# Re-ordered step schedule around the late table halves and batch transposes, with the layer 1 ReLU split into two steps per tile

A Trainium2 kernel in raw Bass, reviewed for correctness before it was run.

## The reference

~~~python
import numpy as np
import jax
import jax.numpy as jnp
def _softmax(x, axis=-1):
    return jax.nn.softmax(x, axis=axis)
def _gelu(x):
    return jax.nn.gelu(x, approximate=True)
def _silu(x):
    return jax.nn.silu(x)
def _sigmoid(x):
    return jax.nn.sigmoid(x)
def _layernorm(x, axis=-1, eps=1e-05):
    m = jnp.mean(x, axis=axis, keepdims=True)
    v = jnp.var(x, axis=axis, keepdims=True)
    return (x - m) / jnp.sqrt(v + eps)
def _scatter_add(tgt, idx, src, axis=0):
    return tgt.at[idx].add(src)
def _segment_sum(src, seg, n):
    return jax.ops.segment_sum(src, seg, n)
kernel_name = 'mk_dlrm_tower_d1_rec_r8_502266'
def setup_inputs(seed: int=0):
    np.random.seed(seed)
    _w = jnp.asarray
    def _rec_inputs():
        import jax
        import jax.numpy as jnp
        _tk = jax.random.key(seed)
        ids = jnp.stack([jax.random.randint(jax.random.fold_in(_tk, 200 + f), (512,), 0, v, jnp.int32) for f, v in enumerate([1000, 12500, 1250, 1000, 1000, 1000, 125000, 1000, 1250, 12500, 1250, 1000, 12500, 12500, 12500, 1000, 12500, 1000, 1000, 1000, 12500, 1000, 1250, 1250, 1250, 1250])], axis=1)
        tbl_0 = 0.05 * jax.random.normal(jax.random.fold_in(_tk, 500 + 0), (1000, 128), jnp.float32)
        tbl_1 = 0.05 * jax.random.normal(jax.random.fold_in(_tk, 500 + 1), (12500, 128), jnp.float32)
        tbl_2 = 0.05 * jax.random.normal(jax.random.fold_in(_tk, 500 + 2), (1250, 128), jnp.float32)
        tbl_3 = 0.05 * jax.random.normal(jax.random.fold_in(_tk, 500 + 3), (1000, 128), jnp.float32)
        tbl_4 = 0.05 * jax.random.normal(jax.random.fold_in(_tk, 500 + 4), (1000, 128), jnp.float32)
        tbl_5 = 0.05 * jax.random.normal(jax.random.fold_in(_tk, 500 + 5), (1000, 128), jnp.float32)
        tbl_6 = 0.05 * jax.random.normal(jax.random.fold_in(_tk, 500 + 6), (125000, 128), jnp.float32)
        tbl_7 = 0.05 * jax.random.normal(jax.random.fold_in(_tk, 500 + 7), (1000, 128), jnp.float32)
        tbl_8 = 0.05 * jax.random.normal(jax.random.fold_in(_tk, 500 + 8), (1250, 128), jnp.float32)
        tbl_9 = 0.05 * jax.random.normal(jax.random.fold_in(_tk, 500 + 9), (12500, 128), jnp.float32)
        tbl_10 = 0.05 * jax.random.normal(jax.random.fold_in(_tk, 500 + 10), (1250, 128), jnp.float32)
        tbl_11 = 0.05 * jax.random.normal(jax.random.fold_in(_tk, 500 + 11), (1000, 128), jnp.float32)
        tbl_12 = 0.05 * jax.random.normal(jax.random.fold_in(_tk, 500 + 12), (12500, 128), jnp.float32)
        tbl_13 = 0.05 * jax.random.normal(jax.random.fold_in(_tk, 500 + 13), (12500, 128), jnp.float32)
        tbl_14 = 0.05 * jax.random.normal(jax.random.fold_in(_tk, 500 + 14), (12500, 128), jnp.float32)
        tbl_15 = 0.05 * jax.random.normal(jax.random.fold_in(_tk, 500 + 15), (1000, 128), jnp.float32)
        tbl_16 = 0.05 * jax.random.normal(jax.random.fold_in(_tk, 500 + 16), (12500, 128), jnp.float32)
        tbl_17 = 0.05 * jax.random.normal(jax.random.fold_in(_tk, 500 + 17), (1000, 128), jnp.float32)
        tbl_18 = 0.05 * jax.random.normal(jax.random.fold_in(_tk, 500 + 18), (1000, 128), jnp.float32)
        tbl_19 = 0.05 * jax.random.normal(jax.random.fold_in(_tk, 500 + 19), (1000, 128), jnp.float32)
        tbl_20 = 0.05 * jax.random.normal(jax.random.fold_in(_tk, 500 + 20), (12500, 128), jnp.float32)
        tbl_21 = 0.05 * jax.random.normal(jax.random.fold_in(_tk, 500 + 21), (1000, 128), jnp.float32)
        tbl_22 = 0.05 * jax.random.normal(jax.random.fold_in(_tk, 500 + 22), (1250, 128), jnp.float32)
        tbl_23 = 0.05 * jax.random.normal(jax.random.fold_in(_tk, 500 + 23), (1250, 128), jnp.float32)
        tbl_24 = 0.05 * jax.random.normal(jax.random.fold_in(_tk, 500 + 24), (1250, 128), jnp.float32)
        tbl_25 = 0.05 * jax.random.normal(jax.random.fold_in(_tk, 500 + 25), (1250, 128), jnp.float32)
        _rk = jax.random.fold_in(_tk, 7)
        r_dense_features = -0.000520686 + 1.00062 * jax.random.normal(jax.random.fold_in(_rk, 101), (512, 128), jnp.float32)
        W_top1 = 0.0405887 * jax.random.normal(jax.random.fold_in(_tk, 801), (607, 512), jnp.float32)
        W_top2 = 0.0441942 * jax.random.normal(jax.random.fold_in(_tk, 802), (512, 256), jnp.float32)
        W_top3 = 0.0625 * jax.random.normal(jax.random.fold_in(_tk, 803), (256, 1), jnp.float32)
        b_top1 = jnp.zeros((512,), jnp.float32)
        b_top2 = jnp.zeros((256,), jnp.float32)
        return (r_dense_features, ids, tbl_0, tbl_1, tbl_2, tbl_3, tbl_4, tbl_5, tbl_6, tbl_7, tbl_8, tbl_9, tbl_10, tbl_11, tbl_12, tbl_13, tbl_14, tbl_15, tbl_16, tbl_17, tbl_18, tbl_19, tbl_20, tbl_21, tbl_22, tbl_23, tbl_24, tbl_25, W_top1, b_top1, W_top2, b_top2, W_top3)
    r_dense_features, ids, tbl_0, tbl_1, tbl_2, tbl_3, tbl_4, tbl_5, tbl_6, tbl_7, tbl_8, tbl_9, tbl_10, tbl_11, tbl_12, tbl_13, tbl_14, tbl_15, tbl_16, tbl_17, tbl_18, tbl_19, tbl_20, tbl_21, tbl_22, tbl_23, tbl_24, tbl_25, W_top1, b_top1, W_top2, b_top2, W_top3 = _rec_inputs()
    def _L0_rec_setup():
        import jax, jax.numpy as jnp
        import numpy as np
        B, F, D = (2048, 26, 128)
        key = jax.random.key(seed)
        k1, k2 = jax.random.split(key)
        dense_features = jax.random.normal(k1, (B, D), dtype=jnp.float32)
        sparse_values = jax.random.normal(k2, (B, F, D), dtype=jnp.float32)
        return {'dense_features': dense_features, 'sparse_values': sparse_values}
    _L0_rec_all = _L0_rec_setup()
    _L0_rec_in = {k: v for k, v in _L0_rec_all.items() if k in ()}
    del _L0_rec_all
    return {'r_dense_features': r_dense_features, 'ids': ids, 'tbl_0': tbl_0, 'tbl_1': tbl_1, 'tbl_2': tbl_2, 'tbl_3': tbl_3, 'tbl_4': tbl_4, 'tbl_5': tbl_5, 'tbl_6': tbl_6, 'tbl_7': tbl_7, 'tbl_8': tbl_8, 'tbl_9': tbl_9, 'tbl_10': tbl_10, 'tbl_11': tbl_11, 'tbl_12': tbl_12, 'tbl_13': tbl_13, 'tbl_14': tbl_14, 'tbl_15': tbl_15, 'tbl_16': tbl_16, 'tbl_17': tbl_17, 'tbl_18': tbl_18, 'tbl_19': tbl_19, 'tbl_20': tbl_20, 'tbl_21': tbl_21, 'tbl_22': tbl_22, 'tbl_23': tbl_23, 'tbl_24': tbl_24, 'tbl_25': tbl_25, 'W_top1': W_top1, 'b_top1': b_top1, 'W_top2': W_top2, 'b_top2': b_top2, 'W_top3': W_top3}
def reference(r_dense_features, ids, tbl_0, tbl_1, tbl_2, tbl_3, tbl_4, tbl_5, tbl_6, tbl_7, tbl_8, tbl_9, tbl_10, tbl_11, tbl_12, tbl_13, tbl_14, tbl_15, tbl_16, tbl_17, tbl_18, tbl_19, tbl_20, tbl_21, tbl_22, tbl_23, tbl_24, tbl_25, W_top1, b_top1, W_top2, b_top2, W_top3):
    import jax
    import jax.numpy as jnp
    def _L0_rec_ref(dense_features, sparse_values):
        import jax, jax.numpy as jnp
        import numpy as np
        B, F, D = (2048, 26, 128)
        sd = jnp.einsum('bfd,bd->bf', sparse_values, dense_features)
        ss = jnp.einsum('bfd,bgd->bfg', sparse_values, sparse_values)
        iu, ju = jnp.triu_indices(F, k=1)
        pairs = ss[:, iu, ju]
        return jnp.concatenate([dense_features, sd, pairs], axis=1)
    e = jnp.stack([tbl_0[ids[:, 0]], tbl_1[ids[:, 1]], tbl_2[ids[:, 2]], tbl_3[ids[:, 3]], tbl_4[ids[:, 4]], tbl_5[ids[:, 5]], tbl_6[ids[:, 6]], tbl_7[ids[:, 7]], tbl_8[ids[:, 8]], tbl_9[ids[:, 9]], tbl_10[ids[:, 10]], tbl_11[ids[:, 11]], tbl_12[ids[:, 12]], tbl_13[ids[:, 13]], tbl_14[ids[:, 14]], tbl_15[ids[:, 15]], tbl_16[ids[:, 16]], tbl_17[ids[:, 17]], tbl_18[ids[:, 18]], tbl_19[ids[:, 19]], tbl_20[ids[:, 20]], tbl_21[ids[:, 21]], tbl_22[ids[:, 22]], tbl_23[ids[:, 23]], tbl_24[ids[:, 24]], tbl_25[ids[:, 25]]], axis=1)
    z = _L0_rec_ref(r_dense_features, e)
    z = z.reshape(z.shape[0], -1)
    h = jnp.concatenate([z, r_dense_features], axis=1)
    h = jnp.maximum(h @ W_top1 + b_top1, 0.0)
    h = jnp.maximum(h @ W_top2 + b_top2, 0.0)
    y = h @ W_top3
    return y
_drawn_inputs = setup_inputs
def setup_inputs(seed=0):
    import zlib
    import numpy as np
    out = dict(_drawn_inputs(seed))
    spreads = {'b_top1': (0.0, 0.1), 'b_top2': (0.0, 0.1)}
    factors = {}
    for name, (base, spread) in spreads.items():
        noise = np.random.default_rng([zlib.crc32(name.encode()), seed]).standard_normal(out[name].shape)
        drawn = base * np.exp(spread * noise) if base else spread * noise
        out[name] = jnp.asarray(drawn.astype(out[name].dtype))
    for name, factor in factors.items():
        out[name] = (out[name] * factor).astype(out[name].dtype)
    return out
~~~

## The kernel before

This version passed the check below.

~~~python
import itertools
from contextlib import ExitStack
import concourse.bass as bass
from concourse import mybir
BATCH = 512
FEATURES = 26
DIM = 128
TILE = 128
TILES = BATCH // TILE
HIDDEN1 = 512
HIDDEN2 = 256
SLOT_PITCH = 32
ONEHOT_TABLES = [0, 3, 4, 2, 5, 7, 11, 15, 17, 18, 19, 21]
ONEHOT_ROWS = [1250 if f in (2, 8, 10, 22, 23, 24, 25) else 1000 for f in ONEHOT_TABLES]
ROW_PARTS = 125
CHUNKS = [rows // ROW_PARTS for rows in ONEHOT_ROWS]
ROW_PIECES = [(0, 112), (112, ROW_PARTS)]
ID_ROWS = 32
IDS_AHEAD = 3
STAGES = 3
TABLE_BUFFERS = STAGES
STAGE_CHUNKS = [max(CHUNKS[s::STAGES]) for s in range(STAGES)]
ID_BUFFERS = 3
SLOTS = FEATURES + 1
GATHERED_TABLES = [f for f in range(FEATURES) if f not in ONEHOT_TABLES]
N_ONEHOT = len(ONEHOT_TABLES)
N_GATHERED = len(GATHERED_TABLES)
DENSE_SLOT = N_ONEHOT
FIRST_GATHERED_SLOT = N_ONEHOT + 1
SLOT_FEATURE = ONEHOT_TABLES + [FEATURES] + GATHERED_TABLES
PAIR_CHUNKS = 4
BIAS_ROW = SLOTS
FULL_COPIES = [(0, 0, 4, 1), (1, 0, 23, 1), (2, 0, 8, 1), (3, 0, 0, 1)]
PAIR_COPIES = [(q, c, a, step, PAIR_CHUNKS, SLOTS if q == 0 else SLOT_PITCH) for q, c, a, step in FULL_COPIES]
PAIR_COPIES += [(1, 0, 8, 1, 4, 12), (2, 0, 19, 3, 1, 23), (0, 0, 16, 1, 3, 18), (2, 1, 20, 1, 3, 22)]
PAIR_COPIES += [(3, 0, 12, 1, 4, 16), (2, 0, 3, 1, 4, 8), (0, 0, 0, 2, 2, 3)]
def dlrm_tower(nc, gather_ids, onehot_ids, spread, tables, dense_t, w_pairs, w_dense, small, w2, identity,
               out):
    F32, I32 = mybir.dt.float32, mybir.dt.int32
    F16, F32R = mybir.dt.float16, mybir.dt.float32r
    ALU, ACT = mybir.AluOpType, mybir.ActivationFunctionType
    BATCH_T = 4
    BATCHES = -(-N_GATHERED // BATCH_T)
    BATCH_SIZE = [min(BATCH_T, N_GATHERED - BATCH_T * b) for b in range(BATCHES)]
    QUARTER = TILE // 4
    GATHERS_AHEAD, GATHERS_PER_TABLE = 4, 3
    LATER_GATHERS = GATHERS_AHEAD + GATHERS_PER_TABLE * (N_ONEHOT + 1)
    HELD_BY_DOTS = {37: 1, 44: 2, 51: 3}
    WARMING = 29
    WARMING_BETWEEN = 6
    CHUNKS1 = HIDDEN1 // 128
    CHUNKS2 = HIDDEN2 // 128
    ctx = ExitStack()
    with ctx:
        def sb(name, shape, dt=F32):
            return ctx.enter_context(nc.sbuf_tensor(name, shape, dt))
        def pb(name, shape):
            return ctx.enter_context(nc.psum_tensor(name, shape, F32))
        def sem(name):
            return ctx.enter_context(nc.semaphore(name))
        gather_idx = sb("gather_idx", [128, TILES, N_GATHERED], I32)
        rows = sb("rows", [128, 2, N_GATHERED, DIM])
        embT = sb("embT", [128, BATCH, SLOT_PITCH])
        pairs = sb("pairs", [128, 2, PAIR_CHUNKS, TILE])
        ident = sb("ident", [128, 128])
        ids_i = sb("ids_i", [ID_ROWS, BATCH], I32)
        ids_f = sb("ids_f", [128, BATCH], F16)
        spread_f = sb("spread_f", [128, N_ONEHOT * ROW_PARTS], F16)
        ids_h = sb("ids_h", [ROW_PARTS, ID_BUFFERS, BATCH], F16)
        warmed = sb("warmed", [128, 128], F16)
        zeros = sb("zeros", [128, 128], F16)
        table = [sb(f"table{i}", [ROW_PARTS, n, DIM]) for i, n in enumerate(STAGE_CHUNKS)]
        high = [sb(f"high{i}", [ROW_PARTS, n, DIM], F32R) for i, n in enumerate(STAGE_CHUNKS)]
        low = [sb(f"low{i}", [ROW_PARTS, n, DIM], F32R) for i, n in enumerate(STAGE_CHUNKS)]
        onehot = [sb(f"onehot{i}", [ROW_PARTS, n, BATCH], F32R) for i, n in enumerate(STAGE_CHUNKS)]
        denseT = sb("denseT", [128, BATCH])
        wp = sb("wp", [128, PAIR_CHUNKS, HIDDEN1])
        wd = sb("wd", [128, 2, HIDDEN1])
        w2s = sb("w2s", [128, CHUNKS1, HIDDEN2])
        smalls = sb("smalls", [128, 2 * CHUNKS2])
        b2s, w3s = smalls[:, 0:CHUNKS2], smalls[:, CHUNKS2:2 * CHUNKS2]
        y = wd[0:1, 1, :]
        h1 = sb("h1", [128, 2, CHUNKS1, TILE])
        h2 = sb("h2", [128, 2, CHUNKS2, TILE])
        turned = pb("turned", [128, BATCH_T, TILE])
        dots = pb("dots", [128, QUARTER, 2 * SLOT_PITCH])
        hidden = [pb(f"hidden{i}", [128, CHUNKS1, TILE]) for i in range(2)]
        last_layers = pb("last_layers", [128, 512])
        HALF_BATCH = BATCH // 2
        banks = [dots[:, 8 * i:8 * (i + 1), :].rearrange("p a b -> p (a b)") for i in range(4)]
        relative = banks[2:4]
        selected = [banks[0], banks[1], hidden[0].rearrange("p a b -> p (a b)")]
        late = {N_ONEHOT - 2: last_layers[:, 0:HALF_BATCH],
                N_ONEHOT - 1: hidden[1][:, 0:2, :].rearrange("p a b -> p (a b)")}
        def hidden_block(t, m):
            if t == TILES - 1 and m >= CHUNKS1 // 2:
                return turned[:, m, :]
            return hidden[t % 2][:, m, :]
        gather_ids_loaded = sem("gather_ids_loaded")
        ident_loaded = sem("ident_loaded")
        spread_loaded = sem("spread_loaded")
        onehot_ids_loaded = sem("onehot_ids_loaded")
        first_loaded = [sem(f"first_loaded{i}") for i in range(2)]
        table_loaded = [sem(f"table_loaded{i}") for i in range(TABLE_BUFFERS)]
        mlp_loaded = sem("mlp_loaded")
        dense_loaded = sem("dense_loaded")
        gathered = [[sem(f"gathered{i}_{b}") for b in range(BATCHES)] for i in range(2)]
        zeros_ready = sem("zeros_ready")
        ids_padded = sem("ids_padded")
        spread_padded = sem("spread_padded")
        ids_converted = sem("ids_converted")
        ids_spread = sem("ids_spread")
        ids_relative = sem("ids_relative")
        high_ready = sem("high_ready")
        low_ready = sem("low_ready")
        onehot_ready = sem("onehot_ready")
        table_selected = sem("table_selected")
        table_placed = sem("table_placed")
        dense_placed = sem("dense_placed")
        weights_added = sem("weights_added")
        transposed = sem("transposed")
        batch_placed = [sem("batch_placed_act"), sem("batch_placed_dve")]
        pairs_filled = sem("pairs_filled")
        pads_zeroed = sem("pads_zeroed")
        dots_done = sem("dots_done")
        pairs_copied = [sem("pairs_copied_act"), sem("pairs_copied_dve")]
        layer1_done = sem("layer1_done")
        h1_ready = sem("h1_ready")
        layer2_done = sem("layer2_done")
        h2_ready = [sem("h2_ready_act"), sem("h2_ready_dve")]
        layer3_done = sem("layer3_done")
        y_ready = sem("y_ready")
        stored = sem("stored")
        def half(i):
            return CHUNKS[i] // 2
        def parts(i):
            return [(0, half(i)), (half(i), CHUNKS[i])] if i == 0 else [(0, CHUNKS[i])]
        def onehots_to(i, chunk):
            return sum(CHUNKS[0:i]) + chunk + 1
        def highs_to(i, chunk):
            return sum(len(parts(n)) for n in range(i)) + sum(first <= chunk for first, _ in parts(i))
        def lows_to(i, chunk):
            return 2 * i + 1 + chunk // half(i)
        def loads_of(i):
            return i // TABLE_BUFFERS + (i % TABLE_BUFFERS > 0)
        NAMES = {"T": "table", "D": "dots", "C": "copies", "B": "batch", "P": "dense", "L": "layer1", "R": "relu1",
                 "M": "layer2", "H": "relu2", "Y": "layer3", "V": "result", "A": "late half"}
        STEPS = [(NAMES[w[0]], *map(int, w[1:].split("."))) for w in """
            T0 T1 B0.0 T2 T3 B0.1 T4 B0.2 T5 B0.3 T6 B1.0 T7 B1.1 T8 B1.2 T9 B1.3 T10.0 T11.0 B2.0
            D0 C0.0 T10.1 T10.2 T10.3 T10.4 A10 T11.1 T11.2 T11.3 T11.4 C0.1 P0 B2.1 B2.2 A11
            D1 C1.0 B2.3 L0.0 L0.1 R0 C1.1 P1 B3.0 M0 H0
            D2 Y0 C2.0 V0 B3.1 L1.0 L1.1 R1 C2.1 P2 B3.2 M1 H1 B3.3
            D3 Y1 C3.0 V1 L2.0 L2.1 R2 C3.1 P3 M2 H2
            L3.0 Y2 V2 L3.1 R3 M3 H3 Y3 V3""".split()]
        PLACERS = [0, 0, 0, 0, 0, 0, 0, 0, 0, 0, 1, 1, 1, 1, 0, 1]
        BATCHES_BEFORE_LATE = 9
        BATCH_BANKS = "TLTLTLTLTTLTTTTD"
        BEFORE_LATE = BATCH_BANKS.rindex("L", 0, BATCHES_BEFORE_LATE)
        LAST_IN_L = BATCH_BANKS.rindex("L")
        def batch_no(t, b):
            return t * BATCHES + b
        def batch_placer(n):
            return PLACERS[n]
        def placed_by(engine, n):
            return sum(batch_placer(b) == engine for b in range(n))
        MLP_LOADS = [(smalls[:, :], small), (wd[:, :, :], w_dense), (w2s[:, :, :], w2)]
        MLP_LOADS += [(wp[:, c:last, :], w_pairs[:, c:last, :]) for c, last in ((0, 2), (2, PAIR_CHUNKS))]
        MLP_LOADED = 16 * len(MLP_LOADS)
        block = ctx.enter_context(nc.Block())
        @block.sync
        def _(sp):
            def load_rows(i, first, last, done):
                rows_of_part = tables[ONEHOT_TABLES[i]][:, :].rearrange("(p c) d -> p c d", c=CHUNKS[i])
                for a, b in ROW_PIECES:
                    sp.dma_start(table[i % TABLE_BUFFERS][a:b, first:last, :], rows_of_part[a:b, first:last, :]
                                 ).then_inc(done, 16)
            def load_table(i):
                if i >= TABLE_BUFFERS:
                    sp.wait_ge(low_ready, lows_to(i - TABLE_BUFFERS, CHUNKS[i - TABLE_BUFFERS] - 1))
                load_rows(i, 0, CHUNKS[i], table_loaded[i % TABLE_BUFFERS])
            def load_weights(n):
                dst, src = MLP_LOADS[n]
                sp.dma_start(dst, src).then_inc(mlp_loaded, 16)
            sp.dma_start(gather_idx[:, :, :], gather_ids).then_inc(gather_ids_loaded, 16)
            sp.dma_start(spread_f[0:ID_ROWS, :], spread).then_inc(spread_loaded, 16)
            for n, (first, last) in enumerate(parts(0)):
                load_rows(0, first, last, first_loaded[n])
            load_table(1)
            load_table(2)
            sp.dma_start(ident[:, :], identity).then_inc(ident_loaded, 16)
            load_table(3)
            load_table(4)
            sp.dma_start(denseT[:, :], dense_t).then_inc(dense_loaded, 16)
            load_table(5)
            for i in range(6, N_ONEHOT):
                load_table(i)
                if i - 6 < len(MLP_LOADS):
                    load_weights(i - 6)
            sp.wait_ge(y_ready, TILES)
            sp.dma_start(out, y).then_inc(stored, 16)
            sp.wait_ge(stored, 16)
        @block.gpsimd
        def _(pool):
            for start, end in ((ID_ROWS, 64), (64, 128)):
                nc.gpsimd.memset(spread_f[start:end, :], 0.0).then_inc(spread_padded, 1)
            pool.wait_ge(gather_ids_loaded, 16)
            for t in range(TILES):
                for n in range(N_GATHERED):
                    b = n // BATCH_T
                    k = t * N_GATHERED + n
                    if GATHERS_AHEAD + GATHERS_PER_TABLE <= k < LATER_GATHERS:
                        pool.wait_ge(table_selected, (k - GATHERS_AHEAD) // GATHERS_PER_TABLE)
                    if k in HELD_BY_DOTS:
                        pool.wait_ge(dots_done, HELD_BY_DOTS[k])
                    if t >= 2 and n % BATCH_T == 0:
                        pool.wait_ge(transposed, batch_no(t - 2, b) + 1)
                    pool.indirect_dma_start(
                        out=rows[:, t % 2, n, :], out_offset=None, in_=tables[GATHERED_TABLES[n]][:, :],
                        in_offset=bass.IndirectOffsetOnAxis(ap=gather_idx[:, t, n:n + 1], axis=0),
                    ).then_inc(gathered[t % 2][b], 16)
        def transposes_of(n):
            bank = {"L": last_layers[:, :], "D": banks[0]}.get(BATCH_BANKS[n])
            return turned if bank is None else bank.rearrange("p (a b) -> p a b", a=BATCH_T)
        def place_batch(eng, copy, engine, t, b):
            eng.wait_ge(transposed, batch_no(t, b) + 1)
            n, s = BATCH_SIZE[b], FIRST_GATHERED_SLOT + BATCH_T * b
            copy(embT[:, t * TILE:(t + 1) * TILE, s:s + n].rearrange("p b s -> p s b"),
                 transposes_of(batch_no(t, b))[:, 0:n, :]).then_inc(batch_placed[engine], 1)
        COPIES = [[(j, copy) for j in quarters for copy in PAIR_COPIES[0:4]] +
                  [(j, copy) for copy in PAIR_COPIES[4:] for j in quarters] for quarters in ((0, 1), (2, 3))]
        ALL = 2 * len(PAIR_COPIES)
        def copy_dots(eng, copy, engine, t, i):
            if i == 0:
                eng.wait_ge(dots_done, t + 1)
                if t == 0:
                    eng.wait_ge(pairs_filled, 1)
                if t >= 2:
                    eng.wait_ge(layer1_done, 2 * (t - 1))
            for n in range(ALL * i // 2, ALL * (i + 1) // 2):
                j, (q, c, column, step, columns, height) = COPIES[engine][n]
                first = SLOTS * (j % 2) + column
                source = dots[32 * j:32 * j + height, :, first:first + step * (columns - 1) + 1:step]
                under = [k for k in range(n) if COPIES[engine][k][0] == j and COPIES[engine][k][1][0] == q]
                if under:
                    eng.wait_ge(pairs_copied[engine], ALL * t + under[-1] + 1)
                copy(pairs[32 * q:32 * q + height, t % 2, c:c + columns, QUARTER * j:QUARTER * (j + 1)],
                     source.rearrange("p g c -> p c g")).then_inc(pairs_copied[engine], 1)
        @block.scalar
        def _(act):
            def copy(dst, src):
                return nc.scalar.copy(dst, src)
            def relate_ids(i):
                act.wait_ge(ids_spread, i + 1)
                if i >= ID_BUFFERS:
                    act.wait_ge(onehot_ready, onehots_to(i - ID_BUFFERS, CHUNKS[i - ID_BUFFERS] - 1))
                nc.scalar.copy(ids_h[:, i % ID_BUFFERS, :], relative[i % 2][0:ROW_PARTS, :]).then_inc(ids_relative, 1)
            def split_high(i):
                for n, (first, last) in enumerate(parts(i)):
                    if i == 0:
                        act.wait_ge(first_loaded[n], 16 * len(ROW_PIECES))
                    else:
                        act.wait_ge(table_loaded[i % TABLE_BUFFERS], 16 * len(ROW_PIECES) * loads_of(i))
                    if i >= STAGES:
                        act.wait_ge(table_selected, i - STAGES + 1)
                    nc.scalar.copy(high[i % STAGES][:, first:last, :], table[i % TABLE_BUFFERS][:, first:last, :]
                                   ).then_inc(high_ready, 1)
            def step(kind, t, i=0):
                if kind == "table" and i == 0:
                    if t + IDS_AHEAD < N_ONEHOT:
                        relate_ids(t + IDS_AHEAD)
                    if t + STAGES < N_ONEHOT:
                        split_high(t + STAGES)
                    act.wait_ge(table_selected, t + 1)
                    samples = slice(0, HALF_BATCH if t in late else BATCH)
                    nc.scalar.copy(embT[:, samples, t], selected[t % STAGES][:, samples]).then_inc(table_placed, 1)
                elif kind == "late half":
                    act.wait_ge(table_selected, t + 1 + len(late))
                    nc.scalar.copy(embT[:, HALF_BATCH:BATCH, t], late[t]).then_inc(table_placed, 1)
                elif kind == "batch" and batch_placer(batch_no(t, i)) == 0:
                    place_batch(act, copy, 0, t, i)
                elif kind == "copies":
                    copy_dots(act, copy, 0, t, i)
                elif kind == "relu1":
                    for n in range(2):
                        act.wait_ge(layer1_done, 2 * (t + 1) if t < TILES - 1 else 2 * t + 1 + n)
                        blocks = slice(CHUNKS1 // 2 * n, CHUNKS1 // 2 * (n + 1))
                        bank = turned if t == TILES - 1 and n == 1 else hidden[t % 2]
                        nc.scalar.activation(h1[:, t % 2, blocks, :], bank[:, blocks, :], ACT.Relu
                                             ).then_inc(h1_ready, 1)
                elif kind == "relu2":
                    act.wait_ge(layer2_done, CHUNKS2 * t + 1)
                    nc.scalar.activation(h2[:, t % 2, 0, :], last_layers[:, 0:TILE], ACT.Relu,
                                         bias=b2s[:, 0:1]).then_inc(h2_ready[0], 1)
            act.dma_start(ids_i[:, :], onehot_ids).then_inc(onehot_ids_loaded, 16)
            act.wait_ge(zeros_ready, 1)
            nc.scalar.activation(warmed[:, :], zeros[:, :], ACT.Identity)
            act.wait_ge(onehot_ids_loaded, 16)
            nc.scalar.copy(ids_f[0:ID_ROWS, :], ids_i[:, :]).then_inc(ids_converted, 1)
            for i in range(IDS_AHEAD):
                relate_ids(i)
                split_high(i)
            for s in STEPS:
                step(*s)
        @block.vector
        def _(dve):
            def copy(dst, src):
                return nc.vector.tensor_copy(dst, src)
            def make_onehot(i, first, last):
                if i >= STAGES:
                    dve.wait_ge(table_selected, i - STAGES + 1)
                dve.wait_ge(ids_relative, i + 1)
                for c in range(first, last):
                    nc.vector.tensor_scalar(onehot[i % STAGES][:, c, :], ids_h[:, i % ID_BUFFERS, :], float(c),
                                            None, ALU.is_equal).then_inc(onehot_ready, 1)
            def split_low(i, n):
                first, last = half(i) * n, half(i) * (n + 1)
                dve.wait_ge(high_ready, highs_to(i, first))
                if i >= STAGES:
                    dve.wait_ge(table_selected, i - STAGES + 1)
                nc.vector.tensor_tensor(low[i % STAGES][:, first:last, :], table[i % TABLE_BUFFERS][:, first:last, :],
                                        high[i % STAGES][:, first:last, :].bitcast(F32), ALU.subtract
                                        ).then_inc(low_ready, 1)
            def step(kind, t, i=0):
                if kind == "table" and i == 0:
                    if t + 1 < N_ONEHOT:
                        make_onehot(t + 1, 0, 2)
                        split_low(t + 1, 0)
                        make_onehot(t + 1, 2, half(t + 1) + 1)
                        split_low(t + 1, 1)
                        make_onehot(t + 1, half(t + 1) + 1, CHUNKS[t + 1])
                    if t == 2:
                        dve.wait_ge(dense_loaded, 16)
                        nc.vector.tensor_copy(embT[:, :, DENSE_SLOT].rearrange("p (a g u) -> p a u g", u=2, g=QUARTER),
                                              denseT[:, :].rearrange("p (a u g) -> p a u g", u=2, g=QUARTER)
                                              ).then_inc(dense_placed, 1)
                    if t + 1 == N_ONEHOT:
                        dve.wait_ge(mlp_loaded, MLP_LOADED)
                        nc.vector.tensor_tensor(wd[:, 0, :], wd[:, 0, :], wd[:, 1, :], ALU.add
                                                ).then_inc(weights_added, 1)
                        nc.vector.memset(pairs[0:32, :, :, :], 1.0).then_inc(pairs_filled, 1)
                elif kind == "batch" and batch_placer(batch_no(t, i)) == 1:
                    place_batch(dve, copy, 1, t, i)
                elif kind == "copies":
                    copy_dots(dve, copy, 1, t, i)
                elif kind == "relu2":
                    dve.wait_ge(layer2_done, CHUNKS2 * (t + 1))
                    nc.vector.tensor_scalar(h2[:, t % 2, 1, :], hidden[t % 2][:, 0, :], b2s[:, 1:2], 0.0,
                                            ALU.add, ALU.max).then_inc(h2_ready[1], 1)
                elif kind == "result":
                    dve.wait_ge(layer3_done, t + 1)
                    nc.vector.tensor_copy(y[:, t * TILE:(t + 1) * TILE], last_layers[0:1, TILE:2 * TILE]
                                          ).then_inc(y_ready, 1)
            nc.vector.memset(zeros[:, :], 0.0).then_inc(zeros_ready, 1)
            for first, last in ((ID_ROWS, 64), (64, 128)):
                nc.vector.memset(ids_f[first:last, :], 0.0).then_inc(ids_padded, 1)
            nc.vector.memset(embT[:, :, SLOTS:SLOT_PITCH], 0.0).then_inc(pads_zeroed, 1)
            for n in range(2):
                make_onehot(0, half(0) * n, half(0) * (n + 1))
                split_low(0, n)
            for s in STEPS:
                step(*s)
        @block.tensor
        def _(pe):
            def cols(m):
                return slice(128 * m, 128 * (m + 1))
            def spread_ids(i):
                if i == 0:
                    pe.wait_ge(ids_padded, 2)
                    pe.wait_ge(spread_padded, 2)
                    pe.wait_ge(spread_loaded, 16)
                    pe.wait_ge(ids_converted, 1)
                if i >= len(relative):
                    pe.wait_ge(ids_relative, i - len(relative) + 1)
                nc.tensor.matmul(relative[i % 2][0:ROW_PARTS, :], spread_f[:, ROW_PARTS * i:ROW_PARTS * (i + 1)],
                                 ids_f[:, :], start=True, stop=True
                                 ).then_inc(ids_spread, 1)
            def warm(count):
                for _ in range(count):
                    nc.tensor.matmul(last_layers[:, 0:128], zeros[:, :], zeros[:, :], start=True, stop=True)
            def step(kind, t, i=0):
                if kind == "table" and i == 0:
                    if 0 < t < N_ONEHOT - IDS_AHEAD:
                        spread_ids(t + IDS_AHEAD)
                    if t >= STAGES:
                        pe.wait_ge(table_placed, t - STAGES + 1)
                    samples = slice(0, HALF_BATCH if t in late else BATCH)
                    for first, after in ((0, half(t)), (half(t), CHUNKS[t])):
                        order = [(part, c) for c in range(first, after) for part in (high, low)]
                        if t == 0:
                            order = [(part, c) for part in (high, low) for c in range(first, after)]
                        for part, c in order:
                            if c == first and part is high:
                                pe.wait_ge(high_ready, highs_to(t, c))
                            if c == first and part is low:
                                pe.wait_ge(low_ready, lows_to(t, c))
                            if part is high:
                                pe.wait_ge(onehot_ready, onehots_to(t, c))
                            last = nc.tensor.matmul(selected[t % STAGES][:, samples], part[t % STAGES][:, c, :],
                                                    onehot[t % STAGES][:, c, samples],
                                                    start=(part is high and c == 0),
                                                    stop=(part is low and c == CHUNKS[t] - 1))
                    last.then_inc(table_selected, 1)
                    if t == 0:
                        spread_ids(IDS_AHEAD)
                elif kind == "table":
                    if t == N_ONEHOT - 2 and i == 1:
                        placer = batch_placer(BEFORE_LATE)
                        pe.wait_ge(batch_placed[placer], placed_by(placer, BEFORE_LATE + 1))
                    for c in (2 * i - 2, 2 * i - 1):
                        for part in (high, low):
                            last = nc.tensor.matmul(late[t], part[t % STAGES][:, c, :],
                                                    onehot[t % STAGES][:, c, HALF_BATCH:BATCH],
                                                    start=(part is high and c == 0),
                                                    stop=(part is low and c == CHUNKS[t] - 1))
                    if i == 4:
                        last.then_inc(table_selected, 1)
                elif kind == "batch":
                    n = batch_no(t, i)
                    if n == 0:
                        pe.wait_ge(ident_loaded, 16)
                    pe.wait_ge(gathered[t % 2][i], 16 * BATCH_SIZE[i] * (t // 2 + 1))
                    bank = BATCH_BANKS[n]
                    if bank == "D":
                        for engine in range(2):
                            pe.wait_ge(pairs_copied[engine], ALL * t)
                    elif bank in BATCH_BANKS[0:n]:
                        previous = BATCH_BANKS.rindex(bank, 0, n)
                        placer = batch_placer(previous)
                        pe.wait_ge(batch_placed[placer], placed_by(placer, previous + 1))
                    if bank == "L" and n > BEFORE_LATE:
                        pe.wait_ge(table_placed, N_ONEHOT + 1)
                    for m in range(BATCH_SIZE[i]):
                        last = nc.tensor.transpose(transposes_of(n)[:, m, :], rows[:, t % 2, BATCH_T * i + m, :],
                                                   ident[:, :])
                    last.then_inc(transposed, 1)
                elif kind == "dots":
                    for engine in range(2):
                        pe.wait_ge(batch_placed[engine], placed_by(engine, batch_no(t + 1, 0)))
                    if t == 0:
                        pe.wait_ge(pads_zeroed, 1)
                        pe.wait_ge(dense_placed, 1)
                        pe.wait_ge(ids_relative, N_ONEHOT)
                        pe.wait_ge(table_placed, N_ONEHOT)
                    if t == HALF_BATCH // TILE:
                        pe.wait_ge(table_placed, N_ONEHOT + len(late))
                    if t >= 1:
                        for engine in range(2):
                            pe.wait_ge(pairs_copied[engine], ALL * t)
                    for g in range(QUARTER):
                        for h in range(2):
                            s = t * TILE + 2 * (QUARTER * h + g)
                            last = nc.tensor.matmul(dots[64 * h:64 * (h + 1), g, 0:2 * SLOTS],
                                                    embT[:, s:s + 2, :].rearrange("p u s -> p (u s)"),
                                                    embT[:, s:s + 2, 0:SLOTS], start=True, stop=True)
                    last.then_inc(dots_done, 1)
                elif kind == "dense":
                    if t == 0:
                        pe.wait_ge(mlp_loaded, MLP_LOADED)
                        pe.wait_ge(weights_added, 1)
                    if t == 1:
                        pe.wait_ge(table_placed, N_ONEHOT + len(late))
                    if t >= 2:
                        pe.wait_ge(h2_ready[1], t - 1)
                    if t == TILES - 1:
                        for engine in range(2):
                            pe.wait_ge(batch_placed[engine], placed_by(engine, batch_no(TILES, 0)))
                    for m in range(CHUNKS1):
                        nc.tensor.matmul(hidden_block(t, m), wd[:, 0, cols(m)], denseT[:, t * TILE:(t + 1) * TILE],
                                         start=(m == 0 or t == TILES - 1 and m == CHUNKS1 // 2), stop=False,
                                         skip_group_check=True)
                elif kind == "layer1":
                    if i == 0:
                        for engine in range(2):
                            pe.wait_ge(pairs_copied[engine], ALL * (t + 1))
                    for m in (2 * i, 2 * i + 1):
                        for c in range(PAIR_CHUNKS):
                            last = nc.tensor.matmul(hidden_block(t, m), wp[:, c, cols(m)], pairs[:, t % 2, c, :],
                                                    start=False, stop=(c == PAIR_CHUNKS - 1), skip_group_check=True)
                    last.then_inc(layer1_done, 1)
                elif kind == "layer2":
                    if t == 0:
                        placer = batch_placer(LAST_IN_L)
                        pe.wait_ge(batch_placed[placer], placed_by(placer, LAST_IN_L + 1))
                    else:
                        pe.wait_ge(y_ready, t)
                    split, results = CHUNKS1 // 2, (last_layers[:, 0:TILE], hidden[t % 2][:, 0, :])
                    order = [(m, c) for m in range(CHUNKS2) for c in range(CHUNKS1)]
                    if t == TILES - 1:
                        order.sort(key=lambda mc: mc[1] // split)
                    for m, c in order:
                        if m == 0 and c % split == 0:
                            pe.wait_ge(h1_ready, 2 * t + 1 + c // split)
                        last = nc.tensor.matmul(results[m], w2s[:, c, 128 * m:128 * (m + 1)],
                                                h1[:, t % 2, c, :], start=(c == 0), stop=(c == CHUNKS1 - 1))
                        if c == CHUNKS1 - 1:
                            last.then_inc(layer2_done, 1)
                elif kind == "layer3":
                    for c in range(CHUNKS2):
                        pe.wait_ge(h2_ready[c], t + 1)
                        last = nc.tensor.matmul(last_layers[0:1, TILE:2 * TILE], w3s[:, c:c + 1],
                                                h2[:, t % 2, c, :], start=(c == 0), stop=(c == CHUNKS2 - 1))
                    last.then_inc(layer3_done, 1)
            pe.wait_ge(zeros_ready, 1)
            warm(WARMING)
            for i in range(IDS_AHEAD):
                spread_ids(i)
                warm(WARMING_BETWEEN)
            for s in STEPS:
                step(*s)
def pair_row(a, b):
    a, b = min(a, b), max(a, b)
    if b == FEATURES:
        return DIM + a
    return DIM + FEATURES + a * (2 * FEATURES - a - 1) // 2 + b - a - 1
def kernel(**inputs):
    import numpy as np
    import concourse.bacc as bacc
    from concourse.bass_utils import run_bass_kernel_spmd
    ids = np.asarray(inputs["ids"])
    w1 = np.asarray(inputs["W_top1"])
    column = np.zeros((128, PAIR_CHUNKS), int)
    for q, c, a, step, columns, height in PAIR_COPIES:
        column[32 * q:32 * q + height, c:c + columns] = np.arange(a, a + step * columns, step)
    place, placed = np.full((128, PAIR_CHUNKS), w1.shape[0]), set()
    for p, c in itertools.product(range(128), range(PAIR_CHUNKS)):
        pair = frozenset((p % 32, int(column[p, c])))
        if p % 32 < SLOTS and len(pair) == 2 and pair not in placed:
            placed.add(pair)
            place[p, c] = pair_row(*(SLOT_FEATURE[k] for k in pair))
    assert len(placed) == SLOTS * (SLOTS - 1) // 2
    place[BIAS_ROW, 0] = w1.shape[0] + 1
    bias = np.asarray(inputs["b_top1"]).reshape(1, HIDDEN1)
    padded = np.concatenate([w1, np.zeros((1, HIDDEN1), w1.dtype), bias])
    spread = np.zeros((ID_ROWS, N_ONEHOT * ROW_PARTS), np.float16)
    for i in range(N_ONEHOT):
        spread[i, ROW_PARTS * i:ROW_PARTS * (i + 1)] = 1.0
        spread[N_ONEHOT, ROW_PARTS * i:ROW_PARTS * (i + 1)] = np.arange(0, -ONEHOT_ROWS[i], -CHUNKS[i])
    order = np.arange(BATCH).reshape(-1, 2, TILE // 4).transpose(0, 2, 1).reshape(-1)
    ids = ids[order]
    onehot_ids = np.zeros((ID_ROWS, BATCH), np.int32)
    onehot_ids[0:N_ONEHOT] = ids[:, ONEHOT_TABLES].T
    onehot_ids[N_ONEHOT] = 1
    arrays = {
        "gather_ids": ids[:, GATHERED_TABLES].reshape(TILES, TILE, N_GATHERED).transpose(1, 0, 2),
        "onehot_ids": onehot_ids,
        "spread": spread,
        "dense_t": np.asarray(inputs["r_dense_features"]).T,
        "w_pairs": padded[place],
        "w_dense": np.stack([w1[0:DIM], w1[w1.shape[0] - DIM:]], axis=1),
        "small": np.concatenate([np.asarray(inputs[n]).reshape(-1, 128).T for n in ("b_top2", "W_top3")], axis=1),
        "w2": np.asarray(inputs["W_top2"]).reshape(-1, 128, HIDDEN2).transpose(1, 0, 2),
        "identity": np.eye(128, dtype=np.float32),
    }
    arrays |= {f"tbl_{f}": np.asarray(inputs[f"tbl_{f}"]) for f in range(FEATURES)}
    arrays = {n: np.ascontiguousarray(a) for n, a in arrays.items()}
    nc = bacc.Bacc("TRN2", target_bir_lowering=False, num_devices=1)
    aps = {n: nc.dram_tensor(n, a.shape, mybir.dt.from_np(a.dtype), kind="ExternalInput").ap()
           for n, a in arrays.items()}
    out = nc.dram_tensor("out", (1, BATCH), mybir.dt.float32, kind="ExternalOutput").ap()
    dlrm_tower(nc, aps["gather_ids"], aps["onehot_ids"], aps["spread"], [aps[f"tbl_{f}"] for f in range(FEATURES)], aps["dense_t"], aps["w_pairs"], aps["w_dense"],
               aps["small"], aps["w2"], aps["identity"], out)
    r = run_bass_kernel_spmd(nc, [arrays], core_ids=[0])
    return r.results[0]["out"].reshape(BATCH, 1)
~~~

## The change

The change fills idle time on the tensor engine by moving steps in the shared `STEPS` list. The first piece of the late table-10 half now precedes the first dots, and batches B1.2, B1.3 and B2.2 move later. The layer 1 ReLU becomes two separately scheduled steps, so for tile 2 the first half of layer 1 and its ReLU can run before the last dots. Since both halves of tile 2 share one PSUM bank, the second half of its layer 1 waits for the first ReLU.

~~~diff
--- before.py
+++ after.py
@@ -145,14 +145,14 @@
             return i // TABLE_BUFFERS + (i % TABLE_BUFFERS > 0)
         NAMES = {"T": "table", "D": "dots", "C": "copies", "B": "batch", "P": "dense", "L": "layer1", "R": "relu1",
                  "M": "layer2", "H": "relu2", "Y": "layer3", "V": "result", "A": "late half"}
         STEPS = [(NAMES[w[0]], *map(int, w[1:].split("."))) for w in """
-            T0 T1 B0.0 T2 T3 B0.1 T4 B0.2 T5 B0.3 T6 B1.0 T7 B1.1 T8 B1.2 T9 B1.3 T10.0 T11.0 B2.0
-            D0 C0.0 T10.1 T10.2 T10.3 T10.4 A10 T11.1 T11.2 T11.3 T11.4 C0.1 P0 B2.1 B2.2 A11
-            D1 C1.0 B2.3 L0.0 L0.1 R0 C1.1 P1 B3.0 M0 H0
-            D2 Y0 C2.0 V0 B3.1 L1.0 L1.1 R1 C2.1 P2 B3.2 M1 H1 B3.3
-            D3 Y1 C3.0 V1 L2.0 L2.1 R2 C3.1 P3 M2 H2
-            L3.0 Y2 V2 L3.1 R3 M3 H3 Y3 V3""".split()]
+            T0 T1 B0.0 T2 T3 B0.1 T4 B0.2 T5 B0.3 T6 B1.0 T7 B1.1 T8 T9 B1.2 T10.0 B1.3 T11.0 B2.0 T10.1
+            D0 C0.0 T10.2 T10.3 T10.4 A10 T11.1 T11.2 T11.3 T11.4 C0.1 P0 B2.1 A11
+            D1 C1.0 B2.2 B2.3 L0.0 L0.1 R0.0 R0.1 C1.1 P1 B3.0 M0 H0
+            D2 Y0 C2.0 V0 B3.1 L1.0 L1.1 R1.0 R1.1 C2.1 P2 B3.2 M1 H1 B3.3 L2.0 R2.0
+            D3 Y1 C3.0 V1 L2.1 R2.1 C3.1 P3 M2 H2
+            L3.0 R3.0 Y2 V2 L3.1 R3.1 M3 H3 Y3 V3""".split()]
         PLACERS = [0, 0, 0, 0, 0, 0, 0, 0, 0, 0, 1, 1, 1, 1, 0, 1]
         BATCHES_BEFORE_LATE = 9
         BATCH_BANKS = "TLTLTLTLTTLTTTTD"
         BEFORE_LATE = BATCH_BANKS.rindex("L", 0, BATCHES_BEFORE_LATE)
@@ -280,14 +280,13 @@
                     place_batch(act, copy, 0, t, i)
                 elif kind == "copies":
                     copy_dots(act, copy, 0, t, i)
                 elif kind == "relu1":
-                    for n in range(2):
-                        act.wait_ge(layer1_done, 2 * (t + 1) if t < TILES - 1 else 2 * t + 1 + n)
-                        blocks = slice(CHUNKS1 // 2 * n, CHUNKS1 // 2 * (n + 1))
-                        bank = turned if t == TILES - 1 and n == 1 else hidden[t % 2]
-                        nc.scalar.activation(h1[:, t % 2, blocks, :], bank[:, blocks, :], ACT.Relu
-                                             ).then_inc(h1_ready, 1)
+                    act.wait_ge(layer1_done, 2 * (t + 1) if t < TILES - 2 else 2 * t + 1 + i)
+                    blocks = slice(CHUNKS1 // 2 * i, CHUNKS1 // 2 * (i + 1))
+                    bank = turned if t == TILES - 1 and i == 1 else hidden[t % 2]
+                    nc.scalar.activation(h1[:, t % 2, blocks, :], bank[:, blocks, :], ACT.Relu
+                                         ).then_inc(h1_ready, 1)
                 elif kind == "relu2":
                     act.wait_ge(layer2_done, CHUNKS2 * t + 1)
                     nc.scalar.activation(h2[:, t % 2, 0, :], last_layers[:, 0:TILE], ACT.Relu,
                                          bias=b2s[:, 0:1]).then_inc(h2_ready[0], 1)
@@ -471,8 +470,10 @@
                 elif kind == "layer1":
                     if i == 0:
                         for engine in range(2):
                             pe.wait_ge(pairs_copied[engine], ALL * (t + 1))
+                    elif t == TILES - 2:
+                        pe.wait_ge(h1_ready, 2 * t + 1)
                     for m in (2 * i, 2 * i + 1):
                         for c in range(PAIR_CHUNKS):
                             last = nc.tensor.matmul(hidden_block(t, m), wp[:, c, cols(m)], pairs[:, t % 2, c, :],
                                                     start=False, stop=(c == PAIR_CHUNKS - 1), skip_group_check=True)
~~~

## The check

The check is the build for the chip, then a run in the instruction-level simulator with its race detector on. The run must end, and the outputs must be finite and agree with the reference within bounds. The ways it can end:

A. it passes
B. a data race: two accesses to the same memory (SBUF, PSUM or DRAM) that nothing orders, a PSUM bank conflict among them
C. a semaphore race: a wait that different increments can meet, or an increment or clear that is not ordered with a wait and can change what the wait sees
D. deadlock or hang: instructions wait on each other for ever, whether the build finds the cycle, the simulator stops, or the run times out
E. NaN or inf turns up in an output or on the way
F. wrong values: finite, but they differ from the reference by more than the check allows
G. a read of memory that was never written or still holds another tile's data, or an access out of bounds
H. the build refuses the kernel: no space, an operand or instruction that the hardware rules do not allow, or a check of the builder such as low-precision accumulation
I. the chip stops the program with an error

## The review, before the run

ScalarE, VectorE and TensorE walk the same `STEPS` list, so the risk is a broken order or a wait that a moved step can no longer meet.

**`hidden[0]` in tile 2 (least trusted place).** P2 and L2.0 write the bank, R2.0 reads blocks 0–1, L2.1 writes blocks 2–3, and R2.1 reads those.
- `layer1_done` reaches 5 at L2.0 and 6 at L2.1. The ReLU waits for `2 * t + 1 + i`, which is 5 and then 6.
- `h1_ready` reaches 5 only with R2.0, because tiles 0 and 1 give four increments. L2.1 waits for `2 * t + 1` = 5, so the ScalarE read and the TensorE write of one bank do not overlap.
- Between L2.0 and L2.1 the tensor engine runs D3 (the `dots` banks) and Y1 (`last_layers`). No start flag clears the written-bits of `hidden[0]`.
- Blocks 0–1 have had their stop before R2.0 reads them. Blocks 2–3 are still open in that bank, but every dense and layer 1 matmul carries `skip_group_check=True`.
- M2 writes `hidden[0][:, 0, :]` only after `h1_ready` 6.

**Other tiles.** Tiles 0 and 1 still wait for both halves, 2 and then 4. In tile 3 the second half lives in `turned`, so R3.0 (wait 7) runs beside L3.1 in another bank. M3 writes `hidden[1]` block 0 only after `h1_ready` 7.

**`h1` reuse.** R2.0 overwrites the half that M0 read. M0 precedes L2.0 on TensorE, and the wait for 5 covers it. R3.0 against M1 is the same.

**T10.1 before D0.**
- It writes `last_layers[:, 0:256]`, last used by batch 7 (B1.3).
- `BEFORE_LATE` is still 7, since nine batches still precede T10.1. The wait is for 8 placements by ScalarE, which places B1.3 before T11.0.
- Its `high`, `low` and `onehot` chunks were awaited in T10.0 and are not overwritten afterwards.
- D0 falls inside the open group but writes only the `dots` banks. B2.0 uses `turned`.

**Batch order and banks.** Batches are still issued 0 to 15, so `transposed` and `placed_by` keep their meaning.
- B1.2 needs B1.0 placed, B1.3 needs B1.1, and B2.0 needs B1.2. Each placement precedes its use in ScalarE's order.
- B2.2 in `last_layers` waits for `table_placed` 13, given by A10. B2.3 needs B2.1 placed, given before A11.
- M0 waits for the first VectorE placement, B2.2, which VectorE makes after C1.0. C1.0 needs only D1.

**Gathers.**
- B2.0 uses k = 28–31 and needs `table_selected` 9; PE has 12 by then.
- k = 37 waits for `dots_done` 1 and feeds B2.2, now after D1.
- k = 44 needs D1 and feeds B3.0. k = 51 needs D2 and feeds B3.2. No cycle.
- Row buffers are refilled only after the matching `transposed` count.

**Deadlock around D3.**
- TensorE runs B3.3, L2.0, D3, Y1, L2.1. ScalarE runs B3.2, H1, R2.0, C3.0, R2.1, C3.1.
- L2.0 needs C2 complete (66 copies per engine), which B3.3 already required.
- R2.0 needs only L2.0, C3.0 needs D3, L2.1 needs R2.0, and R2.1 needs L2.1. D3 needs B3.2 placed by ScalarE and B3.3 by VectorE; both precede anything that waits on D3.
- M2 needs `y_ready` 2: VectorE's V1 follows C3.0 and needs Y1. The chain ends.

**`pairs` reuse.** C3 fills buffer 1 after `layer1_done` 4, while L2.1 reads buffer 0. Safe.

**Semaphores.** `h1_ready`, `layer1_done`, `table_placed` and `table_selected` each have one incrementing engine, in order. `table_selected` still gives 13 for T10.4 and 14 for T11.4, matching A10 and A11.

**Parsing, shapes, numerics.** `R2.0` parses to (`relu1`, 2, 0), and only ScalarE acts on it. No tile, dtype or accumulation order changes, so values should be the same as before.

The remaining doubt is a simulator rule on reading a bank in which other columns are still accumulating. The skipped group check and the explicit semaphores make that unlikely.

Chances: A 93%, B 2%, C 1%, D 2%, E 0.3%, F 0.7%, G 0.3%, H 0.5%, I 0.2%.

Forecast: A

## The result

The version passed the check. It also gave the right result on a Trainium2 chip.

## An earlier try

An earlier version of this change failed with a data race:

~~~text
PsumBankConflict: PSUM bank conflict (core 0): PE WRITE(hidden0) and the earlier Activation READ(hidden0) both use PSUM bank 5, partitions 0-31, and nothing orders them: the earlier instruction is Activation instruction #126 and engine PE is only synchronized with Activation instructions through #125. Two engines may not access one 2048-byte PSUM bank within the same 32-partition quadrant at the same time, reads included and whether or not their bytes overlap (here partitions 0-127 on Activation and 0-127 on PE): the bank is one single-ported RAM per partition and the hardware does not arbitrate. On trn2 the NEFF runs to completion and NRT reports TRAINIUM_NC_ERROR_TYPE_PSUM_COLLISION (NRT_EXEC_COMPLETED_WITH_ERR, code 1004), a colliding read can return corrupted data and a colliding Activation or DVE write is mostly dropped; measured for every pairing of a PE write, an Activation read or write and a DVE read or write in one block, clean across quadrants and across banks. Order the two with a semaphore wait, or put them on different banks. (neuron-cc's scheduler fences such pairs, in a pass concourse does not run; Tile serializes the accesses to each PSUM bank.)
[cut]
~~~

From that version to this one:

~~~diff
--- before.py
+++ after.py
@@ -471,6 +471,8 @@
                     if i == 0:
                         for engine in range(2):
                             pe.wait_ge(pairs_copied[engine], ALL * (t + 1))
+                    elif t == TILES - 2:
+                        pe.wait_ge(h1_ready, 2 * t + 1)
                     for m in (2 * i, 2 * i + 1):
                         for c in range(PAIR_CHUNKS):
                             last = nc.tensor.matmul(hidden_block(t, m), wp[:, c, cols(m)], pairs[:, t % 2, c, :],
~~~

## Which parts matter

Each of these was run through the same check:

- the change without its part at lines 149 to 154 (from `T0 T1 B0.0 T2 T3 B0.1 T4 B0.2 T5 B0.3 T6 B1.0 T7 B1.1 T8 B1.2 T9 B1.3 `) of the kernel before: deadlocked ("DeadlockException: Deadlock detected! / simulate(): machine quiescent with 31 timeline(s) still parked — deadlock: /   core 0 I-1729: parked on DeviceAcquire { device: Engine { engine: PE, component: WAIT_STAGE }, role: OTHER, parts: DeviceParts { mask: 65535, mode: 0 } }")
- the change without its part at lines 284 to 289 (from `for n in range(2):`) of the kernel before: failed with a data race ("RaceCondition: Single-core race (core 0) / WRITE(h1) without proper synchronization with prior op WRITE(h1) which is Activation instruction #86, but this WRITE is only synchronized with Activation instructions through #80. / Prior Instruction I-496 : ACT Activation wait:S[layer1_done]>=2 out=[dt.float32@h1_set:[[1024, 128], [1, 256]]] in=[dt.float32@hidden0_set:[[512, 128], [1, 256]], 0, 1, 0] func=ActivationFunctionType.Relu  update:S[h1_ready]++1")
- the change without its part at lines 475 to 475 (from `for m in (2 * i, 2 * i + 1):`) of the kernel before: failed with a data race ("PsumBankConflict: PSUM bank conflict (core 0): PE WRITE(hidden0) and the earlier Activation READ(hidden0) both use PSUM bank 5, partitions 0-31, and nothing orders them: the earlier instruction is Activation instruction #126 and engine PE is only synchronized with Activation instructions through #125. Two engines may not access one 2048-byte PSUM bank within the same 32-partition quadrant at the same time, reads included and whether or not their bytes overlap (here partitions 0-127 on Activation and 0-127 on PE): the bank is one single-ported RAM per par")

## Why

**Shared bank in tile 2.** `hidden_block` puts all four blocks of tile 2 in `hidden[0]`. L2.0 finishes blocks 0–1, R2.0 reads them, and L2.1 then writes blocks 2–3 of the same bank. Two orders are needed.
- Write before read: `2 * (t + 1) if t < TILES - 2 else 2 * t + 1 + i` gives R2.0 a wait for 5. The two increments per tile from L0 and L1 make 4, and L2.0 makes 5.
- Read before next write: `pe.wait_ge(h1_ready, 2 * t + 1)` is also a wait for 5. R0.0 to R1.1 give 4, and only R2.0 gives the fifth.

The earlier try lacked the second wait. It failed on exactly this pair: a PE write to `hidden0` against an Activation read of `hidden0`. Leaving the wait out of the final version gave the same message. That the columns differ does not help, because the PSUM page of the Trainium skill counts a collision per bank and 32-partition quadrant, whether or not the bytes overlap.

**Why no other tile needs that wait.** Tiles 0 and 1 read only after both halves, at 2 and 4. In tile 3 the second half goes to `turned`, so L3.1 and R3.0 use different banks. M2 writes block 0 of `hidden[0]` after `h1_ready` 6. M3 writes block 0 of `hidden[1]` after 7, when tile 3's only ReLU on that bank is done.

**Schedule and ReLU body must change together.** Two runs decide this.
- With the old list, `R0` parses with `i=0`, so each tile gives one `h1_ready` increment instead of two. In code order stand R0, M0, H0, and later R1. By reading, TensorE in M0 waits for `h1_ready` 2. The next increment is in R1, which ScalarE reaches only after H0. H0 waits for `layer2_done` 1, which M0 must give. The run did deadlock with a PE instruction parked; the message does not name the step.
- With the old body under the new list, R0.0 and R0.1 each write both halves of tile 0's part of `h1`. The run reported an `h1` write not ordered with an earlier Activation write that carries `layer1_done>=2`, a value that among the ReLUs only tile 0 uses.

**Reuse of `h1`.** R2.0 overwrites what M0 read and R0.0 wrote. The wait for `layer1_done` 5 covers both, since L2.0 follows M0 on TensorE and M0 waited for tile 0's ReLUs.

**T10.1 before D0.** It writes `last_layers`, last used by B1.3. Nine batches still stand before it, so `BEFORE_LATE` is 7 and `placed_by(placer, BEFORE_LATE + 1)` is 8 ScalarE placements. ScalarE makes the eighth before T11.0. Had the move changed the number of batches ahead of it without a change to `BATCHES_BEFORE_LATE`, the wait could name the wrong batch (not run).

**Moved batches.** They still come in order 0 to 15. B2.2 reuses `last_layers` only after `pe.wait_ge(table_placed, N_ONEHOT + 1)`, met by A10, now well ahead. The gathers held by `dots_done` 1, 2 and 3 feed B2.2, B3.0 and B3.2, which follow D0, D1 and D2.

**Not settled.** The step moves were taken out only all together, and with them the two-part ReLU names. No run isolates T10.1, B1.2, B1.3 or B2.2; their safety rests on the pass and the counts above. No run shown gives a time.

## On a chip

The version also gave the right result on a Trainium2 chip, so what stays open is how other timings on the chip would turn out, since one result shows one timing. The PSUM page says that near the edge of an overlap a colliding read can be wrong even with no error raised, so the ordering rests on the waits in the code and on the race detector.

## The review in hindsight

The forecast of a pass was right. The deciding step was treating `hidden[0]` in tile 2 as one bank shared by two halves and then counting: "`h1_ready` reaches 5 only with R2.0, because tiles 0 and 1 give four increments. L2.1 waits for `2 * t + 1` = 5". That is the wait whose absence gave the bank conflict in the earlier try and in the run without it.

The walk of TensorE and ScalarE around D3 was also sound. It showed that R2.0, which TensorE now waits for, needs nothing later than L2.0, so the added wait cannot close a circle.

The doubt left at the end, a simulator rule on reading a bank while other columns still accumulate, is closed by the pass. The PSUM page could have settled the hardware side beforehand: it allows a synchronised read of a partial sum in the middle of a group.

## What to carry to other kernels

When a reader of a PSUM bank is split so that half of it runs earlier, check that the writer of the other half waits for that reader, even if the columns differ: the bank and quadrant collide, not the bytes. Count the semaphore to the exact increment that the early read gives. When a step in a shared schedule is split in two, check the step's body and every later wait value with it, since an old list under a new body deadlocked (by reading, on a semaphore left short of increments) and a new list over an old body wrote the same buffer twice.
